# A change to a kernel

A Trainium2 kernel in raw Bass. Each change is traced through the code before it is run; then its result is given, and at the end why.

## The inputs

From the reference program:

~~~python
kernel_name = 'mk_gps_d2_gnn_r8_f0ffe3'
~~~

The reference program's inputs, by name, type and shape:

~~~text
x: float32 [3125, 512]
src: int32 [53125]
dst: int32 [53125]
edge_attr_32: float32 [53125, 32]
edge_attr_4: float32 [53125, 4]
L0_gnn_Wk: float32 [512, 512]
L0_gnn_bk: float32 [512]
L0_gnn_Wq: float32 [512, 512]
L0_gnn_bq: float32 [512]
L0_gnn_Wv: float32 [512, 512]
L0_gnn_bv: float32 [512]
L0_gnn_Wff: float32 [512, 512]
L0_gnn_bff: float32 [512]
L0_mix_qkv_w: float32 [1536, 512]
L0_mix_qkv_b: float32 [1536]
L0_mix_out_w: float32 [512, 512]
L0_mix_out_b: float32 [512]
L0_mix_ln_gamma: float32 [512]
L0_mix_ln_beta: float32 [512]
L0_ffn_Wg: float32 [512, 8]
L0_ffn_bg: float32 [8]
L0_ffn_W1: float32 [8, 512, 256]
L0_ffn_b1: float32 [8, 256]
L0_ffn_W2: float32 [8, 256, 512]
L0_ffn_b2: float32 [8, 512]
L1_gnn_W_pre0: float32 [128, 128]
L1_gnn_b_pre0: float32 [128]
L1_gnn_W_pre1: float32 [128, 128]
L1_gnn_W_nd0: float32 [128, 128]
L1_gnn_b_nd0: float32 [128]
L1_gnn_W_nd1: float32 [128, 128]
L1_gnn_W_g1: float32 [256, 256]
L1_gnn_b_g1: float32 [256]
L1_gnn_W_g2: float32 [256, 256]
L1_gnn_b_g2: float32 [256]
L1_gnn_W_f1: float32 [32, 32]
L1_gnn_W_f2: float32 [32, 512]
L1_gnn_W_s1: float32 [384, 32]
L1_gnn_W_s2: float32 [32, 512]
L1_gnn_W_o0: float32 [128, 128]
L1_gnn_b_o0: float32 [128]
L1_gnn_W_o1: float32 [128, 128]
L1_mix_W_qkv: float32 [1536, 512]
L1_mix_W_proj: float32 [512, 512]
L1_mix_b_proj: float32 [512]
L1_ffn_Wg: float32 [512, 16]
L1_ffn_bg: float32 [16]
L1_ffn_We: float32 [16, 512, 512]
L1_ffn_be: float32 [16, 512]
~~~

## The kernel

This version passes the check below. Parts that the changes do not touch are left out, as marked.

~~~python
from contextlib import ExitStack
import concourse.bass as bass
from concourse import mybir
F32 = mybir.dt.float32
I32 = mybir.dt.int32
I16 = mybir.dt.int16
BF16 = mybir.dt.bfloat16
F16 = mybir.dt.float16
ALU = mybir.AluOpType
ACT = mybir.ActivationFunctionType
AX = mybir.AxisListType.X
RMAX = bass.bass_isa.ReduceOp.max
P = 128
N = 3125
D = 512
NT = -(-N // P)
NP = NT * P
E = 53125
EU = 16
ET = -(-E // (P * EU)) * EU
EB = ET // EU
EH = EU // 2
U = 5
NB = NT // U
H = 8
DH = D // H
KC = D // P
ACCW = D + H
HW = D // 2 + H // 2
# ... lines 30 to 37 left out
HID = 32
STATS = 7
ST = (ET * P + NT * (P - 1)) // P
# ... lines 41 to 55 left out
DW = 3 * P + HID
SW = 3 * P + D
def need(eng, sem, value):
    if isinstance(value, int) and value <= 0:
        return
    eng.wait_ge(sem, value)
# ... lines 62 to 74 left out
class Stage:
    def __init__(self, nc, name):
        self.nc, self.name, self.ctx, self.sems = nc, name, ExitStack(), []
    def __enter__(self):
        self.ctx.__enter__()
        return self
    def __exit__(self, *a):
        if self.sems:
            self.nc.clear_and_free_semaphores(self.sems)
            self.nc.all_engine_barrier()
        return self.ctx.__exit__(*a)
    def sb(self, name, shape, dt=F32):
        return self.ctx.enter_context(self.nc.sbuf_tensor(f"{self.name}_{name}", shape, dt))
    def ps(self, name, shape, dt=F32):
        return self.ctx.enter_context(self.nc.psum_tensor(f"{self.name}_{name}", shape, dt))
    def sem(self, name):
        self.sems.append(self.nc.alloc_semaphore(name=f"{self.name}_{name}"))
        return self.sems[-1]
class Steps:
    def __init__(self, eng, sem, per_pass):
        self.eng, self.sem, self.per_pass, self.base, self.k = eng, sem, per_pass, 0, 0
# ... lines 96 to 104 left out
def norm_factors(vec, s_step, at, keep, tmp, eps=1e-5):
# ... lines 106 to 126 left out
def clear_sums(eng, s_z, zero, acc, width, k):
    rows = acc[1].rearrange("(p r) w -> p (r w)", p=P)
# ... lines 129 to 132 left out
def sort_keys(vec, s_k, s_key, s_cnt, s_member, sort, keep):
# ... lines 134 to 180 left out
    def rows(c):
# ... lines 182 to 204 left out
def front0(nc, io, keep):
    with Stage(nc, "f0") as s:
        sort = keep.sort
        s.sb("tables_tail", [P, 3 * ACCW + 10 * D - NT * D // 2])
        W = s.sb("w", [P, KC, 3 * D])
        bq, bkv = s.sb("bq", [P, KC]), s.sb("bkv", [P, 2, D])
        gamma, beta = s.sb("gamma", [P, KC]), s.sb("beta", [P, KC])
        half, upper = s.sb("half", [P, 2]), s.sb("upper", [P, P])
        ones, zeros = s.sb("ones", [P, P]), s.sb("zeros", [P, D])
        bias, xn, xnT, xhT, rows = keep.tables.bias, keep.tables.xn, keep.tables.xnT, keep.tables.xhT, keep.tables.rows
# ... lines 215 to 218 left out
        sort.groups, sort.zero = s.sb("groups", [P, NT]), s.sb("zero", [P, 1])
# ... lines 220 to 225 left out
        s_w, s_wm = [s.sem(f"weights{k}") for k in range(3)], [s.sem(f"mixer_weights{k}") for k in range(3)]
# ... lines 227 to 251 left out
        with nc.Block() as block:
# ... lines 253 to 500 left out
            def _(act):
# ... lines 502 to 549 left out
                def part(n, k):
# ... lines 551 to 575 left out
            def _(pe):
# ... lines 577 to 646 left out
                def sums(b, last):
# ... lines 648 to 681 left out
def attend0(nc, io, keep):
    with Stage(nc, "s0") as s:
        R, NL, T, VH = 12, 2, 3, H // 2
        MESSAGE, SUM, ADD, LEAD = 7, 8, 9, 4
        G = ST // 4
# ... lines 687 to 690 left out
        kv = s.sb("kv", [P, R, D + ACCW])
        line, ones1 = free[0:1, 5 * D:6 * D].bitcast(BF16).rearrange("p (k n) -> p k n", k=NL), s.sb("ones1", [1, P], BF16)
# ... lines 693 to 709 left out
        def half(t, k):
            return kv[:, t % R, D + HW * k:D + HW * (k + 1)]
        def weights(t, k):
            return half(t, k)[:, D // 2:HW]
        with nc.Block() as block:
            @block.sync
            def _(sp):
# ... lines 717 to 719 left out
                def line_in(q):
                    need(sp, s_bc, q - NL + 1)
                    sp.dma_start(line[:, q % NL, :], lines[q:q + 1, :]).then_inc(s_line[q % NL], 16)
# ... lines 723 to 725 left out
            def _(pool):
# ... lines 727 to 732 left out
                def message(t):
                    pool.wait_ge(s_exp, t // 4 + 1)
                    pool.wait_ge(s_g[t % R], 16 * (t // R + 1))
                    rows = half(t, 0)[:, 0:D // 2].rearrange("p (h d) -> p h d", h=VH)
                    pool.tensor_tensor(rows, rows, weights(t, 0).unsqueeze(2).broadcast_to([P, VH, DH]), ALU.mult).then_inc(s_first, 1)
# ... lines 738 to 745 left out
            def _(vec):
# ... lines 747 to 752 left out
                def product(t):
                    vec.wait_ge(s_g[t % R], 16 * (t // R + 1))
                    vec.wait_ge(s_mm, t + 1)
                    vec.tensor_tensor(kv[:, t % R, 0:D], pq[t % 2][:], kv[:, t % R, 0:D], ALU.mult).then_inc(s_prod, 1)
                def score(t):
                    vec.wait_ge(s_prod, t + 1)
                    need(vec, s_exp, t // 4 - 3)
                    vec.tensor_reduce(scores(t), by_head(kv[:, t % R, 0:D]), AX, ALU.add).then_inc(s_att, 1)
# ... lines 761 to 807 left out
            def _(act):
# ... lines 809 to 843 left out
                def message(t):
                    act.wait_ge(s_exp, t // 4 + 1)
                    act.wait_ge(s_g[t % R], 16 * (t // R + 1))
                    for h in range(VH):
                        rows = half(t, 1)[:, DH * h:DH * (h + 1)]
# ... lines 849 to 868 left out
            def _(pe):
                pe.wait_ge(s_const, 2)
                def spread(q):
                    pe.wait_ge(s_line[q % NL], 16 * (q // NL + 1))
                    need(pe, s_awayT, q)
                    pe.matmul(pd[:], ones1[:], line[:, q % NL, :], start=True, stop=True).then_inc(s_bc, 1)
# ... lines 875 to 887 left out
                def sums(t):
# ... lines 889 to 932 left out
def merge0(nc, io, keep):
    with Stage(nc, "g0") as s:
        W, w_out = s.sb("w", [P, KC, D]), s.sb("w_out", [P, KC, D])
# ... lines 936 to 940 left out
        s_w, s_extra, s_bias, s_res = s.sem("weights"), s.sem("output_biases"), s.sem("bias_sum"), s.sem("with_biases")
# ... lines 942 to 946 left out
        with nc.Block() as block:
# ... lines 948 to 960 left out
            def _(pool):
                pool.dma_start(extra[:, 0, :], io["b_res"][:, :]).then_inc(s_extra, 16)
                pool.dma_start(extra[:, 1, :], io["b_res2"][:, :]).then_inc(s_extra, 16)
                pool.wait_ge(s_extra, 32)
# ... lines 965 to 970 left out
            def _(vec):
                st = Steps(vec, s_st, 2)
                def norm_edges(i, j):
                    n = U * i + j
                    st.begin(n)
                    sums = keep.acc[:, n, :].rearrange("p (k c) -> p k c", k=2)
# ... lines 977 to 1011 left out
            def _(act):
                act.dma_start(w_out[:], io["w_out0"].rearrange("(c p) n -> p c n", p=P)).then_inc(s_w, 16)
                act.dma_start(W[:], io["w_ff"].rearrange("(c p) n -> p c n", p=P)).then_inc(s_w, 16)
# ... lines 1015 to 1039 left out
            def _(pe):
                def sums(i, j):
# ... lines 1042 to 1044 left out
                    head_sums(pe, q[:, j, :], keep.ksum, pn[n % 2]).then_inc(s_pn, 1)
# ... lines 1046 to 1053 left out
                turn_kv(pe, keep.kv, keep.ident, pk[1]).then_inc(s_kv, 1)
# ... lines 1055 to 1094 left out
def gates0(nc, io, keep):
    with Stage(nc, "r0") as s:
# ... lines 1097 to 1105 left out
        place, pick, part = s.sb("place", [P, NT, NX0]), s.sb("pick", [P, 2, NT, NX0]), s.sb("part", [P, 2, NT, NX0])
# ... lines 1107 to 1109 left out
        padded, rows = s.sb("padded", [P, NX0], I32), s.sb("rows", [P, 2, NT], I32)
        pos, row, tile = (s.sb(n, [P, 2, NT]) for n in ("pos", "row", "tile"))
        reached, owner = s.sb("reached", [1, XO, NX0]), s.sb("owner", [1, XO])
        with ExitStack() as early:
            xT = early.enter_context(nc.sbuf_tensor("r0_xT", [P, 2, KC, U * P], F32))
# ... lines 1115 to 1120 left out
        s_w, s_up, s_xn, s_tp, s_xT, s_l, s_lT, s_g, s_e, s_v = (s.sem(n) for n in (
            "weights", "constants", "normed", "transposed", "xT", "logits", "logitsT", "turned", "exps", "steps"))
# ... lines 1123 to 1306 left out
def experts0(nc, io, keep):
    with Stage(nc, "e0") as s:
        FC = QF // P
        RX, RY = 6, 4
        xrow, xT = s.sb("xrow", [P, RX, D]), s.sb("xT", [P, 2, D])
        pre, hid, hT = (s.sb(n, [P, 2, QF]) for n in ("pre", "hid", "hT"))
        y = s.sb("y", [P, RY, D])
        tp, py = ([s.ps(f"{n}{k}", [P, D]) for k in range(2)] for n in ("tp", "py"))
# ... lines 1315 to 1317 left out
        line, junk = s.sb("line", [P, 2, EH, P], I16), s.sb("junk", [P, 2, P])
        go, leads = s.sb("go", [P, 2, ET]), s.sb("leads", [P, ET], I32)
        s_low, s_cnt, s_lead, s_lead_out = (s.sem(n) for n in ("lower", "counts", "lead_steps", "leads_out"))
        s_line = [s.sem(f"line{k}") for k in range(2)]
        s_zero, s_z = s.sem("zero"), s.sem("sums_cleared")
        s_x, s_out = ([s.sem(f"{n}{k}") for k in range(r)] for n, r in (("gathered", RX), ("row_out", RY)))
        s_tp, s_xT, s_h, s_pre, s_hid, s_tg, s_hT, s_mm, s_y = (s.sem(n) for n in (
            "transposed", "xT", "hidden", "biased", "gelus", "gelusT", "hT", "products", "rows"))
        with nc.Block() as block:
            @block.sync
            def _(sp):
# ... lines 1329 to 1331 left out
                for n in range(XS):
# ... lines 1333 to 1336 left out
                    if n == 2 * EB + 1:
                        sp.wait_ge(s_lead, LEAD_STEPS)
                        sp.dma_start(io["lead_ix1"][:, :], leads[:]).then_inc(s_lead_out, 16)
# ... lines 1340 to 1344 left out
            def _(pool):
                pool.memset(zero[:], 0.0).then_inc(s_zero, 1)
                sources = io["src_lines"]
                def lines(b):
                    need(pool, s_cnt, EH * (b - 1))
                    mine = sources[EH * P * b:EH * P * (b + 1)].partition_broadcast(P)
                    pool.dma_start(line[:, b % 2].rearrange("p t n -> p (t n)"), mine).then_inc(s_line[b % 2], 16)
# ... lines 1352 to 1362 left out
            def _(vec):
                expert = []
                def first(n):
# ... lines 1366 to 1369 left out
                    vec.tensor_tensor(pre[:, n % 2, :], ph[n % 2][:, 0:QF], keep.b1[:, expert[n], :], ALU.add).then_inc(s_pre, 1)
# ... lines 1371 to 1382 left out
                for n in range(XS + 2):
# ... lines 1384 to 1391 left out
                    if n == 2 * EB:
                        vec.wait_ge(s_cnt, ET)
                        lead_rows(vec, s_lead, keep.src, count, spare, go, leads)
            @block.scalar
            def _(act):
                def turned(n):
                    act.wait_ge(s_tp, n + 1)
                    need(act, s_h, n - 1)
                    act.activation(xT[:, n % 2, :], tp[n % 2][:], ACT.Copy).then_inc(s_xT, 1)
                def gelu(n):
                    act.wait_ge(s_pre, n + 1)
# ... lines 1403 to 1417 left out
            def _(pe):
# ... lines 1419 to 1450 left out
                for n in range(XS + 2):
                    if n + 1 < XS:
                        turn(n + 1)
                    if n < XS:
                        hidden(n)
                    if 1 <= n <= XS:
# ... lines 1457 to 1465 stand in the diff
        w_s = s.sb("w_s", [P, 2, HID])
        xn = s.sb("xn", [P, U, D])
        xT = s.sb("xT", [P, 2, KC, GN])
# ... lines 1469 to 1475 stand in the diff
        s_w, s_wab = s.sem("weights"), s.sem("folded")
        s_xn, s_res, s_tp, s_xT, s_p0, s_p0T, s_pr, s_drow = (s.sem(n) for n in (
            "normed", "residual", "transposed", "xT", "scalars", "scalarsT", "projections", "destination_rows"))
        s_sq, s_sum, s_n1, s_g1, s_g1T, s_g2, s_g2T, s_x1, s_nd, s_row = (s.sem(n) for n in (
            "squares", "square_sums", "norms", "hidden", "hiddenT", "gates", "gatesT", "gated", "node_rows", "rows"))
        s_xout, s_rout = s.sem("xT_out"), s.sem("rows_out")
        RG = 2 * U
        back, tmp = s.sb("back", [P, RG, D]), s.sb("tmp", [P, 2, U])
        resid = s.sb("resid", [P, 2, NT])
        s_back = [s.sem(f"row_back{k}") for k in range(RG)]
# ... lines 1486 to 1493 stand in the diff
                sp.dma_start(w_s[:, 0], io["w_s1"][0:P, :]).then_inc(s_w, 16)
                sp.dma_start(w_s[:, 1], io["w_s1"][P:2 * P, :]).then_inc(s_w, 16)
# ... lines 1496 to 1498 left out
                by_s = io["srow"].rearrange("(t p) w -> p t w", p=P)
                by_d = io["drow"].rearrange("(t p) w -> p t w", p=P)
                sums = io["acc1"][0][0:NP, :].rearrange("(t p) w -> p t w", p=P)
                def body(i):
                    for j in range(U):
                        sp.wait_ge(s_xT, U * i + j + 1)
                        sp.dma_start(io["xhT"][U * i + j].rearrange("p (c n) -> p c n", c=KC), xT[:, i % 2, :, P * j:P * (j + 1)]).then_inc(s_xout, 16)
                    sp.wait_ge(s_drow, U * (i + 1))
                    sp.dma_start(by_d[:, U * i:U * (i + 1), :], drow[:]).then_inc(s_rout, 16)
# ... lines 1508 to 1516 stand in the diff
            def _(pool):
                def gathers(i):
# ... lines 1519 to 1529 left out
            def _(vec):
# ... lines 1531 to 1534 left out
                    vec.scalar_tensor_tensor(keep.X[:, n, :], back[:, 2 * (n % U) + k, :], keep.gates[:, k, n:n + 1], keep.X[:, n, :],
                                             ALU.mult, ALU.add).then_inc(s_a1 if k else s_a0, 1)
                def factors(i):
# ... lines 1538 to 1545 stand in the diff
                        if 1 <= j <= U:
                            add(n - 1, 1)
                        if j >= 2:
                            vec.wait_ge(s_a1, n - 1)
                            vec.bn_stats(keep.stats[:, n - 2, :], keep.X[:, n - 2, :]).then_inc(s_stats, 1)
                    vec.wait_ge(s_stats, U * (i + 1))
                    norm_factors(vec, s_v, NORM * i, factors(i), tmp)
                def inverse_roots(i):
                    nodes = slice(U * i, U * (i + 1))
# ... lines 1555 to 1566 left out
                def square_sums(i):
                    vec.wait_ge(s_sq, i + 1)
                    vec.tensor_tensor(sq[:, 0, :], sq[:, 0, :], sq[:, 1, :], ALU.add).then_inc(s_sum, 1)
                    vec.wait_ge(s_sum, 2 * i + 1)
                    vec.tensor_tensor(sq[:, 0, :], sq[:, 0, :], sq[:, 2, :], ALU.add).then_inc(s_sum, 1)
                def node_row(i, j):
# ... lines 1573 to 1588 stand in the diff
                        vec.wait_ge(s_v, NORM * (i + 2))
                        normed(i + 1)
                    if i + 2 < NB:
                        back_rows(i + 2)
                    vec.wait_ge(s_g2T, 4 * (i + 1))
                    need(vec, s_nd, U * i)
                    vec.tensor_tensor(gated[:], xT[:, i % 2, 1:4, :], g2[:, 1, :].unsqueeze(1).broadcast_to([P, 3, GN]),
# ... lines 1596 to 1605 left out
            def _(act):
# ... lines 1607 to 1613 left out
                def turned(i):
# ... lines 1615 to 1622 left out
                    act.activation(sq[:], xT[:, i % 2, 1:4, :], ACT.Square).then_inc(s_sq, 1)
# ... lines 1624 to 1640 left out
                def body(i):
# ... lines 1642 to 1652 left out
                    for j in range(U):
                        act.wait_ge(s_pr, U * i + j + 1)
                        act.activation(drow[:, j, :], pr[j % 2][:, 0:DW], ACT.Copy).then_inc(s_drow, 1)
# ... lines 1656 to 1670 left out
            def _(pe):
# ... lines 1672 to 1680 left out
                def scalars(i):
                    pe.wait_ge(s_xT, U * (i + 1))
                    need(pe, s_row, U * i)
                    for h in range(2):
                        pe.matmul(pr[h][:, 0:HW], w_pre0[:], xT[:, i % 2, 0, HW * h:HW * (h + 1)], start=True, stop=True).then_inc(s_p0, 1)
                def hidden(i):
                    need(pe, s_g2T, 4 * i)
                    for k in range(4):
                        f, h = k // 2, k % 2
                        half = slice(HW * h, HW * (h + 1))
                        pe.matmul(pg[k][:, 0:HW], w_g1[:, 0, P * f:P * (f + 1)], xT[:, i % 2, 0, half], start=True, stop=False)
                        if k == 0:
# ... lines 1693 to 1698 stand in the diff
                        if j >= 2:
                            pe.wait_ge(s_drow, n - 1)
                        cols = slice(P * j, P * (j + 1))
                        for c in range(3):
                            pe.matmul(pr[j % 2][:, P * c:P * (c + 1)], xT[:, i % 2, 1 + c, cols], w_pre1[:], start=True, stop=True)
                        pe.matmul(pr[j % 2][:, 3 * P:DW], p0[:, cols], w_s[:, 0, :], start=True, stop=True).then_inc(s_pr, 1)
                def gates(i):
                    pe.wait_ge(s_g1T, 4 * (i + 1))
                    for k in range(4):
                        f, h = k // 2, k % 2
                        half = slice(HW * h, HW * (h + 1))
                        pe.matmul(pg[k][:, 0:HW], w_g2[:, 0, P * f:P * (f + 1)], g1[:, 0, half], start=True, stop=False)
                        pe.matmul(pg[k][:, 0:HW], w_g2[:, 1, P * f:P * (f + 1)], g1[:, 1, half], start=False, stop=True).then_inc(s_g2, 1)
                def sources(i):
                    pe.wait_ge(s_x1, i + 1)
                    pe.wait_ge(s_drow, U * (i + 1))
                    for j in range(U):
# ... lines 1716 to 1718 left out
                        cols = slice(P * j, P * (j + 1))
                        pe.matmul(pr[j % 2][:, 0:P], g2[:, 0, cols], w_nd0[:], start=True, stop=True)
                        for c in range(3):
                            ins = pe.matmul(pr[j % 2][:, P * (c + 1):P * (c + 2)], gated[:, c, cols], w_nd1[:], start=True, stop=True)
# ... lines 1723 to 1729 stand in the diff
                    destinations(i)
                    gates(i)
                    if i + 1 < NB:
                        turns(i + 1)
                    sources(i)
def edges1(nc, io, keep):
    with Stage(nc, "m1") as s:
        S, R, B = 12, 4, 4
# ... lines 1738 to 1757 stand in the diff
        w = s.sb("w", [P, 2, D])
        xs, xd = s.sb("xs", [P, 2, D]), s.sb("xd", [P, 2, 3 * P])
        dot = s.sb("dot", [P, 2, P])
# ... lines 1761 to 1768 stand in the diff
        s_add = [s.sem(f"added{k}") for k in range(R)]
# ... lines 1770 to 1776 stand in the diff
        s_two, s_pq, s_pn, s_po, s_turn, s_kw = (s.sem(n) for n in (
            "ones", "query_products", "head_sums", "output_products", "kv_turned", "folded"))
        s_px, s_q, s_key, s_val, s_kvs, s_kv = (s.sem(n) for n in (
            "mixer_products", "queries", "keys", "values", "kv_sums", "kv"))
# ... lines 1781 to 1792 left out
        with nc.Block() as block:
            @block.sync
            def _(sp):
                def line_in(g):
                    need(sp, s_same, g - G + 1)
                    mine = io["src_lines"][BW * g:BW * (g + 1)].partition_broadcast(P)
                    sp.dma_start(line[:, g % G].rearrange("p t n -> p (t n)"), mine).then_inc(s_line[g % G], 16)
                def attributes(b):
                    need(sp, s_h, EU // B * (b - 1))
                    sp.dma_start(attr[:, b % 2, :], io["attr"][b]).then_inc(s_attr[b % 2], 16)
                def node_in(m, h):
                    if m < NT:
                        need(sp, s_px, PX * (m - 2) + 2)
                    else:
                        sp.wait_ge(s_px, PX * (min(m - 2, NT - 1)) + 2)
# ... lines 1808 to 1832 stand in the diff
            def _(pool):
                def gather(b, k):
                    t = EU * b + k
                    need(pool, s_msg, t - S + 1)
                    need(pool, s_h, 4 * b + k // 4 - 1)
                    for n, row, table in ((0, drow[:, k % SD, :], io["drow"]), (1, srow[:, (EU * b + k) % S, :], io["srow"])):
                        pool.indirect_dma_start(
                            row, None, table,
                            bass.IndirectOffsetOnAxis(ap=ig[:, n, t:t + 1], axis=0),
                        ).then_inc(s_g[t % S], 16)
                def scatter(b, k):
# ... lines 1844 to 1847 left out
                    pool.indirect_dma_start(
                        io["acc1"][k % NACC], bass.IndirectOffsetOnAxis(ap=il[:, t:t + 1], axis=0),
                        out[:, k % R, :], None, compute_op=ALU.add,
                    ).then_inc(s_add[k % R], 16)
                def body(b):
                    for k in range(EU):
                        if there := at(b, k + GATHER):
# ... lines 1855 to 1864 stand in the diff
                scatter(EB - 1, EU - 2)
                scatter(EB - 1, EU - 1)
                for r in range(R):
# ... lines 1868 to 1878 stand in the diff
                vec.wait_ge(s_pre, 2)
                st = Steps(vec, s_st, DV)
                def pair(b, k):
                    vec.wait_ge(s_g[(EU * b + k) % S], 32 * ((EU * b + k) // S + 1))
                    vectors = drow[:, k % SD, 0:3 * P]
                    vec.tensor_tensor(vectors, vectors, srow[:, (EU * b + k) % S, 0:3 * P], ALU.mult).then_inc(s_prod, 1)
# ... lines 1885 to 1949 left out
                def by_heads():
                    vec.wait_ge(s_half, 16)
                    vec.wait_ge(s_two, 2)
                    vec.wait_ge(s_kvs, 2 * NT + 1)
# ... lines 1954 to 1964 left out
                def kv_sums(n, part):
                    chunks, width = (slice(0, 3), 3) if part == 0 else (slice(3, KC), 1)
                    vec.wait_ge(s_px, PX * n + 3 + part)
                    vec.wait_ge(s_kvs, 2 * n + part + 1)
                    vec.tensor_tensor(kvs[:, chunks, :], kvs[:, chunks, :],
# ... lines 1970 to 1975 stand in the diff
                def body(b):
                    for k in range(EU):
# ... lines 1978 to 1983 left out
                for b in range(EB):
                    body(b)
                residual(NT - 1)
# ... lines 1987 to 2003 stand in the diff
                    need(act, s_msg, t - 1)
                    act.activation(xs[:, par, :], srow[:, (EU * b + k) % S, 3 * P:SW], ACT.Copy, scale=sh[:, t, 0:1])
                    for c in range(3):
                        ins = act.activation(xd[:, par, P * c:P * (c + 1)], srow[:, (EU * b + k) % S, P * (4 + c):P * (5 + c)], ACT.Copy,
                                             scale=sh[:, t, 1 + c:2 + c])
# ... lines 2009 to 2029 left out
                def away_from(q, a):
                    if a == 0:
                        act.wait_ge(s_line[q % G], 16 * (q // G + 1))
# ... lines 2033 to 2040 left out
                def rows(b, k):
# ... lines 2042 to 2045 left out
                def mixer(b, k):
                    h, j = slot(b, k)
                    n = kv_node(h)
                    if n is not None and j == 6:
                        act.wait_ge(s_px, PX * n + 2)
                        act.wait_ge(s_val, n + 1)
                        act.activation(val[:, :, 0:P], px[:].rearrange("p (c n) -> p c n", c=KC), ACT.Copy).then_inc(s_val, 1)
# ... lines 2053 to 2093 left out
            def _(pe):
                pe.wait_ge(s_pre, 2)
                def inner(b, k):
# ... lines 2097 to 2100 left out
                    for c in range(3):
                        ins = pe.matmul(pip[:, P * (k % B):P * (k % B + 1)], drow[:, k % SD, P * c:P * (c + 1)], keep.ident[:],
                                        start=c == 0, stop=c == 2)
                    ins.then_inc(s_ip, 1)
                def mixer(b, k):
                    h, j = slot(b, k)
                    n = kv_node(h)
# ... lines 2108 to 2114 stand in the diff
                    if n is not None and j in (4, 5):
                        if j == 4:
                            pe.wait_ge(s_key, n + 1)
                        rows(n, (2 * (j - 4), 2 * (j - 4) + 1), 2 * D)
                    if n is not None and j == 7:
                        pe.wait_ge(s_val, n + 2)
                        for c in range(3):
                            ins = pe.matmul(px[:, (P + 1) * c:(P + 1) * (c + 1)], key[:, P * c:P * (c + 1)], val[:, c, :],
# ... lines 2123 to 2125 left out
                    if n is not None and j == 0:
                        pe.wait_ge(s_kvs, 2 * n + 2)
                        pe.matmul(px[:, 0:P + 1], key[:, 3 * P:D], val[:, 3, :], start=True, stop=True).then_inc(s_px, 1)
                    if h == FOLD and j == 2:
                        pe.wait_ge(s_kv, 2)
                        turn_kv(pe, kvs, keep.ident, px).then_inc(s_turn, 1)
                    if h == FOLD and j >= 4:
                        c = j - 4
                        if c == 0:
                            pe.wait_ge(s_wp, 16)
# ... lines 2136 to 2141 left out
                def rows(n, chunks, first):
# ... lines 2143 to 2147 left out
                def query(n, j):
# ... lines 2149 to 2166 left out
                    elif j == 5:
                        pe.wait_ge(s_rq, n + 1)
                        if n == 0:
                            pe.wait_ge(s_heads, 16)
# ... lines 2171 to 2173 left out
                    elif j in (6, 7):
                        if j == 6:
                            if n == 0:
                                pe.wait_ge(s_extra, 16)
                                pe.wait_ge(s_two, 2)
# ... lines 2179 to 2184 left out
                def hidden(b, k):
# ... lines 2186 to 2188 left out
                    for n in range(B):
                        rows = slice(HID * n, HID * (n + 1))
# ... lines 2191 to 2197 left out
                def weights(b, k):
# ... lines 2199 to 2203 left out
                    pe.matmul(pwf[k % 2][:], hid[turned, par, P:2 * P], w_f2[turned, :], start=True, stop=True).then_inc(s_wm, 1)
                def sums(b, k):
# ... lines 2206 to 2230 left out
def merge1(nc, io, keep):
    with Stage(nc, "g1") as s:
# ... lines 2233 to 2235 left out
        s_w = s.sem("weights")
# ... lines 2237 to 2239 left out
        with nc.Block() as block:
            @block.sync
            def _(sp):
                def body(i):
                    for j in range(U):
                        n = U * i + j
                        need(sp, s_ta, n - U + 1)
                        rows = bass.ds(n * P, P)
                        sp.dma_start(a0[:, j, :], io["acc1"][0][rows, :]).then_inc(s_in[j], 16)
                        sp.dma_start(a1[:, j, :], io["acc1"][1][rows, :]).then_inc(s_in[j], 16)
# ... lines 2250 to 2318 left out
def route1(nc, io, keep):
    with Stage(nc, "r1") as s:
        xn, xT = s.sb("xn", [P, U, D]), s.sb("xT", [P, U, D])
        sums = s.sb("sums", [P, NT, KC])
        wg, bg, order = s.sb("wg", [P, KC, NX1]), s.sb("bg", [P, NX1]), s.sb("order", [P, NX1])
# ... lines 2324 to 2326 left out
        s_w, s_f, s_xn, s_tp, s_xT, s_sum, s_mean, s_l, s_st, s_e = (s.sem(n) for n in (
            "weights", "valid_factors", "normed", "transposed", "xT", "sums", "mean", "logits", "steps", "exps"))
        s_out = [s.sem(f"xT_out{j}") for j in range(U)]
        with nc.Block() as block:
            @block.sync
            def _(sp):
# ... lines 2333 to 2335 left out
                def body(i):
                    for j in range(U):
                        sp.wait_ge(s_xT, U * i + j + 1)
                        sp.dma_start(io["xhT"][U * i + j], xT[:, j, :]).then_inc(s_out[j], 16)
# ... lines 2340 to 2343 left out
            def _(act):
                def body(i):
                    for j in range(U):
# ... lines 2347 to 2350 left out
                        act.activation(xT[:, j, :], tp[j % 2][:], ACT.Copy).then_inc(s_xT, 1)
# ... lines 2352 to 2355 left out
            def _(vec):
                vec.tensor_tensor(keep.rstd[:], keep.rstd[:], keep.valid[:], ALU.mult).then_inc(s_f, 1)
                vec.wait_ge(s_f, 1)
                def body(i):
# ... lines 2360 to 2364 left out
                    for j in range(U):
                        n = U * i + j
                        vec.wait_ge(s_xT, n + 1)
                        vec.tensor_reduce(sums[:, n, :], xT[:, j, :].rearrange("p (c n) -> p c n", c=KC), AX, ALU.add).then_inc(s_sum, 1)
# ... lines 2369 to 2416 left out
def linear1(nc, io, keep):
    with Stage(nc, "l1") as s:
        W, be = s.sb("w", [P, KC, D]), s.sb("be", [P, D])
        xT, y, out = s.sb("xT", [P, U, D]), s.sb("y", [P, U, D]), s.sb("out", [P, U, D])
        pout = [s.ps(f"pout{k}", [P, D]) for k in range(U)]
        s_w, s_mm, s_y, s_o = s.sem("weights"), s.sem("products"), s.sem("biased"), s.sem("rows")
        s_x = [s.sem(f"xT_in{j}") for j in range(U)]
        s_out = [s.sem(f"out{j}") for j in range(U)]
        with nc.Block() as block:
            @block.sync
            def _(sp):
                e = sp.value_load(keep.expert[0:1, 0:1], min_val=0, max_val=NX1 - 1)
                sp.dma_start(W[:], io["we"][bass.ds(e, 1)].rearrange("a (c p) n -> p (a c) n", p=P)).then_inc(s_w, 16)
                sp.dma_start(be[:], io["be"][bass.ds(e, 1)].rearrange("a n -> (a n)").partition_broadcast(P)).then_inc(s_w, 16)
                def body(i):
                    for j in range(U):
                        n = U * i + j
                        need(sp, s_mm, n - U + 1)
                        sp.dma_start(xT[:, j, :], io["xhT"][n]).then_inc(s_x[j], 16)
# ... lines 2436 to 2463 left out
            def _(act):
                def body(i):
                    for j in range(U):
                        n = U * i + j
                        act.wait_ge(s_o, n + 1)
                        rows = N - P * (NT - 1) if last_tile(n) else P
                        act.dma_start(io["out"][bass.ds(P * n, rows), :], out[0:rows, j, :]).then_inc(s_out[j], 16)
# ... lines 2471 to 2473 left out
class Kept:
    pass
def program(nc, io, stop=99):
    with Stage(nc, "keep") as s:
        keep = Kept()
        keep.acc = s.sb("x", [P, NT, ACCW])
        keep.X = keep.acc[:, :, 0:D]
        keep.ident = s.sb("ident", [P, P])
        keep.stats = s.sb("stats", [P, NT, 6])
        keep.mean, keep.rstd, keep.rstd2 = (s.sb(n, [P, NT]) for n in ("mean", "rstd", "rstd2"))
        keep.valid = s.sb("valid", [P, NT])
        keep.src = s.sb("src", [P, ET])
        todo = [stop]
        def run(stage, *more):
            todo[0] -= 1
            if todo[0] >= 0:
                stage(nc, io, keep, *more)
        with Stage(nc, "keep0") as s0:
            keep.kv, keep.ksum = s0.sb("kv", [P, KC, P]), s0.sb("ksum", [P, KC, P])
            keep.slot, keep.loc, keep.owner = s0.sb("slot", [P, ST, 2], I32), s0.sb("loc", [P, ST]), s0.sb("owner", [1, ST], I32)
            keep.sort = Kept()
            with ExitStack() as early:
                keep.sort.rec = early.enter_context(nc.sbuf_tensor("sort_rec", [P, ET, 2], I32))
                keep.sort.key, keep.sort.idx, keep.sort.hi, keep.sort.lane = (
                    early.enter_context(nc.sbuf_tensor(f"sort_{n}", [P, ET], I32)) for n in ("key", "idx", "hi", "lane"))
                keep.sort.group, keep.sort.pos = (early.enter_context(nc.sbuf_tensor(f"sort_{n}", [P, ET], F32)) for n in ("group", "pos"))
            keep.free = s0.sb("free", [P, ST * H])
            with Stage(nc, "queries") as s1:
# ... lines 2502 to 2507 left out
                with ExitStack() as early:
                    keep.tables.bias, keep.tables.xn, keep.tables.xnT, keep.tables.xhT, keep.tables.rows = (
                        early.enter_context(nc.sbuf_tensor(f"tables_{n}", [P, k, w], F32)) for n, k, w in (
                            ("bias", 3, D), ("xn", 2, D), ("xnT", 3, D), ("xhT", 2, D), ("rows", 3, ACCW)))
                keep.Qlow = s1.sb("q_low", [P, NT, D], BF16)
                run(front0)
                run(attend0)
            run(merge0)
        run(norm_rows, "n0")
        with Stage(nc, "routes") as s1:
            keep.gates, keep.pos = s1.sb("gates", [P, 2, NT]), s1.sb("pos", [P, 2, NT], I32)
            with Stage(nc, "keep2") as s2:
                keep.w1, keep.w2 = s2.sb("w1", [P, NX0, KC, QF]), s2.sb("w2", [P, NX0, QF // P, D])
                keep.b1, keep.b2 = s2.sb("b1", [P, NX0, QF]), s2.sb("b2", [P, NX0, D])
# ... lines 2522 to 2532 stand in the diff
            run(route1)
            run(linear1)
        return keep
def layouts(a, np):
    f = np.float32
    pad = ET * P - E
# ... lines 2539 to 2546 left out
    order = np.concatenate([np.arange(P), (P + np.arange(D - P).reshape(P, 3).T).reshape(-1)])
# ... lines 2548 to 2623 left out
def tensors(nc, arrays):
    io = {name: nc.dram_tensor(f"in_{name}", v.shape, mybir.dt.from_np(v.dtype), kind="ExternalInput").ap()
          for name, v in arrays.items()}
    for name, shape in SCRATCH.items():
        io[name] = nc.dram_tensor(f"mid_{name}", shape, F32, kind="Internal").ap()
    io["acc1"] = [nc.dram_tensor(f"mid_acc1{k}", [ACCR, D], F32, kind="Internal").ap() for k in range(NACC)]
    io["loc_l"] = nc.dram_tensor("mid_loc_l", [ST, P], BF16, kind="Internal").ap()
    io["slots"] = nc.dram_tensor("mid_slots", [P * ST, 2], I32, kind="Internal").ap()
    io["lead_ix1"] = nc.dram_tensor("mid_lead_ix1", [P, ET], I32, kind="Internal").ap()
# ... lines 2633 to 2644 left out
~~~

## The check

Each version is built for the chip and then run in the instruction-level simulator with its race detector on. The run must end, and the outputs must be finite and agree with the reference within bounds. A version can fail by a data race, a semaphore race, a deadlock, NaN or inf, wrong values, a read of memory that it has not written, or a refusal by the build. The simulator fills memory that was never written with NaN and refuses most reads of bytes that still belong to an earlier tile.

## Change 1, to the kernel above

~~~diff
--- before.py
+++ after.py
@@ -1457,9 +1457,20 @@
                         turn_hidden(n - 1)
                     if n >= 2:
                         output(n - 2)
+def allocate_ahead(nc, s):
+    a = Kept()
+    a.w_c, a.w_s2, a.w_f2, a.w_f1 = s.sb("w_c", [P, HID]), s.sb("w_s2", [P, D]), s.sb("w_f2", [P, D]), s.sb("w_f1", [P, HID])
+    a.sh, a.W = s.sb("sh", [P, ET, 4]), s.sb("w_mix", [P, KC, 3 * D])
+    a.ig, a.il = s.sb("ig", [P, 2, ET], I32), s.sb("il", [P, ET], I32)
+    a.line, a.attr = s.sb("line", [P, 4, 4, P], I16), s.sb("attr", [P, 2, D])
+    a.s_w, a.s_mixw, a.s_ix, a.s_sums = (nc.alloc_semaphore(name=f"ahead_{n}") for n in (
+        "edge_weights", "mixer_weights", "indices", "sums_begun"))
+    a.sems = [a.s_w, a.s_mixw, a.s_ix, a.s_sums]
+    return a
 def tables1(nc, io, keep):
     with Stage(nc, "t1") as s:
         GN, HW = U * P, U * P // 2
+        srow = s.sb("srow", [P, U, D])
         w_pre0, w_pre1, w_nd0, w_nd1 = (s.sb(n, [P, P]) for n in ("w_pre0", "w_pre1", "w_nd0", "w_nd1"))
         w_g1, w_g2 = s.sb("w_g1", [P, 2, 2 * P]), s.sb("w_g2", [P, 2, 2 * P])
         b_g, b_pre0, b_nd0 = s.sb("b_g", [P, 2, 2]), s.sb("b_pre0", [P, 1]), s.sb("b_nd0", [P, P])
@@ -1469,7 +1480,7 @@
         sq, gated = s.sb("sq", [P, 3, GN]), s.sb("gated", [P, 3, GN])
         n1, p0 = s.sb("n1", [P, GN]), s.sb("p0", [P, GN])
         g1, g2 = s.sb("g1", [P, 2, GN]), s.sb("g2", [P, 2, GN])
-        srow, drow = s.sb("srow", [P, U, D]), s.sb("drow", [P, U, DW])
+        drow = s.sb("drow", [P, U, DW])
         tp = [s.ps(f"tp{k}", [P, D]) for k in range(2)]
         pr = [s.ps(f"pr{k}", [P, D]) for k in range(2)]
         pg = [s.ps(f"pg{k}", [P, D]) for k in range(4)]
@@ -1486,8 +1497,9 @@
         s_a0, s_a1, s_stats, s_v, s_r = (s.sem(n) for n in (
             "first_added", "second_added", "stats", "norm_steps", "roots"))
         NORM = STATS + 3
-        ROUT = 64
+        ROUT = 48
         LOADS = 11
+        ahead = keep.ahead
         with nc.Block() as block:
             @block.sync
             def _(sp):
@@ -1508,9 +1520,27 @@
                     sp.dma_start(by_s[:, U * i:U * (i + 1), 0:3 * P], drow[:, :, 0:3 * P]).then_inc(s_rout, 16)
                     sp.wait_ge(s_row, U * (i + 1))
                     sp.dma_start(by_s[:, U * i:U * (i + 1), 3 * P:SW], srow[:]).then_inc(s_rout, 16)
-                    sp.dma_start(sums[:, U * i:U * (i + 1), :], srow[:]).then_inc(s_rout, 16)
+                    sp.dma_start(sums[:, U * i:U * (i + 1), :], srow[:]).then_inc(ahead.s_sums, 16)
+                def edge_weights(k):
+                    if k == 0:
+                        sp.dma_start(ahead.ig[:].rearrange("p k t -> p (k t)"), io["gather_ix"][:, :]).then_inc(ahead.s_ix, 16)
+                        sp.dma_start(ahead.il[:], io["lead_ix1"][:, :]).then_inc(ahead.s_ix, 16)
+                        sp.dma_start(ahead.w_c[:], io["w_s1"][2 * P:3 * P, :]).then_inc(ahead.s_w, 16)
+                        sp.dma_start(ahead.sh[:], io["sh"].rearrange("p (t k) -> p t k", k=4)).then_inc(ahead.s_w, 16)
+                    elif k == 1:
+                        for n in range(4):
+                            rows = slice(HID * n, HID * (n + 1))
+                            sp.dma_start(ahead.w_s2[rows, :], io["w_s2"][:, :]).then_inc(ahead.s_w, 16)
+                            sp.dma_start(ahead.w_f2[rows, :], io["w_f2"][:, :]).then_inc(ahead.s_w, 16)
+                            sp.dma_start(ahead.w_f1[rows, :], io["w_f1"][:, :]).then_inc(ahead.s_w, 16)
+                    elif k == 2:
+                        sp.dma_start(ahead.W[:], io["w_mix1"].rearrange("(c p) n -> p c n", p=P)).then_inc(ahead.s_mixw, 16)
                 for i in range(NB):
                     body(i)
+                    edge_weights(i - 1)
+                sp.wait_ge(ahead.s_ix, 32)
+                sp.wait_ge(ahead.s_w, 224)
+                sp.wait_ge(ahead.s_mixw, 16)
                 sp.wait_ge(s_xout, 16 * NT)
                 sp.wait_ge(s_rout, ROUT * NB)
             @block.gpsimd
@@ -1538,8 +1568,10 @@
                     g, nodes = Kept(), slice(U * i, U * (i + 1))
                     g.stats, g.mean, g.rstd = keep.stats[:, nodes, :], keep.mean[:, nodes], keep.rstd[:, nodes]
                     return g
-                def back_rows(i):
+                def back_rows(i, between=None):
                     for j in range(U + 2):
+                        if j == 4 and between:
+                            between(0)
                         n = U * i + j
                         if j < U:
                             add(n, 0)
@@ -1573,16 +1605,16 @@
                     vec.wait_ge(s_nd, U * i + j + 1)
                     if j == 0:
                         need(vec, s_rout, ROUT * i)
+                        need(vec, ahead.s_sums, 16 * i)
                     vec.tensor_tensor(srow[:, j, 0:P], pr[j % 2][:, 0:P], b_nd0[:], ALU.add)
                     vec.tensor_copy(srow[:, j, P:D], pr[j % 2][:, P:D]).then_inc(s_row, 1)
                 back_rows(0)
                 inverse_roots(0)
                 vec.wait_ge(s_v, NORM)
                 normed(0)
-                back_rows(1)
                 vec.wait_ge(s_w, 16 * LOADS)
                 vec.tensor_tensor(w_s[:, 0, :], w_s[:, 0, :], w_s[:, 1, :], ALU.add).then_inc(s_wab, 1)
-                square_sums(0)
+                back_rows(1, square_sums)
                 inverse_roots(1)
                 def body(i):
                     if i + 1 < NB:
@@ -1693,6 +1725,7 @@
                             pe.wait_ge(s_n1, i + 1)
                         pe.matmul(pg[k][:, 0:HW], w_g1[:, 1, P * f:P * (f + 1)], n1[:, half], start=False, stop=True).then_inc(s_g1, 1)
                 def destinations(i):
+                    pe.wait_ge(s_wab, 1)
                     pe.wait_ge(s_p0T, 2 * (i + 1))
                     for j in range(U):
                         n = U * i + j
@@ -1723,7 +1756,6 @@
                         ins.then_inc(s_nd, 1)
                 turns(0)
                 pe.wait_ge(s_w, 16 * LOADS)
-                pe.wait_ge(s_wab, 1)
                 for i in range(NB):
                     scalars(i)
                     hidden(i)
@@ -1738,20 +1770,18 @@
         SD = EH
         GATHER, PAIR = 10, 8
         BW = B * P
-        w_c, w_s2, w_f2 = s.sb("w_c", [P, HID]), s.sb("w_s2", [P, D]), s.sb("w_f2", [P, D])
-        sh = s.sb("sh", [P, ET, 4])
-        W, half = s.sb("w_mix", [P, KC, 3 * D]), s.sb("half", [P, 2])
+        ahead = keep.ahead
+        s.sems += ahead.sems
+        w_c, w_s2, w_f2, w_f1, sh, W, ig, il, line, attr = (
+            ahead.w_c, ahead.w_s2, ahead.w_f2, ahead.w_f1, ahead.sh, ahead.W, ahead.ig, ahead.il, ahead.line, ahead.attr)
+        half, xT, q, key = s.sb("half", [P, 2]), s.sb("xT", [P, 2, D]), s.sb("q", [P, D]), s.sb("key", [P, D])
         G, DH2 = 4, D // 2
         SLOTS, FOLD = EU // 2, NT + 1
-        xT, q, key = s.sb("xT", [P, 2, D]), s.sb("q", [P, D]), s.sb("key", [P, D])
         val, kvs = s.sb("val", [P, KC, P + 1]), keep.kv
         ksum, z = s.sb("ksum", [P, KC, H]), key[0:H, 0:P]
         two, extra = s.sb("two", [2, P]), s.sb("extra", [2, D])
         w_p, kvw, kvT = W[:, :, D:2 * D], W[:, :, 2 * D:3 * D], key
         heads = val[:].rearrange("p c n -> p (c n)")[0:H, 0:D]
-        ig, il = s.sb("ig", [P, 2, ET], I32), s.sb("il", [P, ET], I32)
-        w_f1, attr = s.sb("w_f1", [P, HID]), s.sb("attr", [P, 2, D])
-        line = s.sb("line", [P, G, B, P], I16)
         srow, drow = s.sb("srow", [P, S, SW]), s.sb("drow", [P, SD, DW])
         ipT, near = s.sb("ipT", [P, BW]), s.sb("near", [P, P])
         soft, hid = s.sb("soft", [P, 2 * P]), s.sb("hid", [P, 2, 2 * P])
@@ -1761,8 +1791,7 @@
         msg, same, out = s.sb("msg", [P, 2, D]), s.sb("same", [P, 2, B, P]), s.sb("out", [P, R, D])
         pip, ph, pm, px = s.ps("pip", [P, D]), s.ps("ph", [P, 2 * P]), s.ps("pm", [P, D]), s.ps("px", [P, D])
         pws, pwf = ([s.ps(f"{n}{k}", [P, D]) for k in range(2)] for n in ("pws", "pwf"))
-        s_w, s_pre = s.sem("weights"), s.sem("prepared")
-        s_ig, s_il = s.sem("gather_ix"), s.sem("lead_ix")
+        s_pre = s.sem("prepared")
         s_line, s_attr = ([s.sem(f"{n}{g}") for g in range(r)] for n, r in (("line", G), ("attributes", 2)))
         s_x = [s.sem(f"xT_in{k}") for k in range(2)]
         s_g = [s.sem(f"gathered{k}") for k in range(S)]
@@ -1770,7 +1799,7 @@
         s_prod, s_ip, s_ipT, s_h, s_soft, s_hid, s_wm, s_wf, s_w2, s_xs, s_st, s_away, s_same, s_msg, s_seg, s_row = (s.sem(n) for n in (
             "pair_products", "inner", "innerT", "hidden_sums", "soft_steps", "hidden", "weight_products", "factors", "edge_weights", "scaled",
             "steps", "distances", "same", "messages", "sums", "rows"))
-        s_mixw, s_half, s_extra, s_wp, s_heads = (s.sem(n) for n in ("mixer_weights", "half", "output_biases", "output_weights", "heads"))
+        s_half, s_extra, s_wp, s_heads = (s.sem(n) for n in ("half", "output_biases", "output_weights", "heads"))
         s_kvT, s_kvw, s_zq, s_rq, s_ps, s_qd, s_x1 = (s.sem(n) for n in (
             "kvT", "folded_weights", "normalizers", "inverses", "inverses_spread", "queries_divided", "x"))
         s_near = s.sem("receiver_sums")
@@ -1808,25 +1837,26 @@
                         need(sp, s_pq, m - 2 - NT + 1)
                     n, cols = m % NT, slice(DH2 * h, DH2 * (h + 1))
                     sp.dma_start(xT[:, m % 2, cols], io["xhT"][n][:, cols]).then_inc(s_x[m % 2], 16)
-                sp.dma_start(ig[:].rearrange("p k t -> p (k t)"), io["gather_ix"][:, :]).then_inc(s_ig, 16)
-                sp.dma_start(il[:], io["lead_ix1"][:, :]).then_inc(s_il, 16)
-                groups, ahead = ET // B, SLOTS // B
+                groups, per_slot = ET // B, SLOTS // B
                 for g in range(groups + G):
                     if g < groups:
                         line_in(g)
                         if g == 0:
                             attributes(0)
-                    h, part = g // ahead - 1, g % ahead
+                        if g == 1:
+                            sp.wait_ge(ahead.s_sums, 16 * NB)
+                            sp.dma_start(half[:], io["half"][:, :]).then_inc(s_half, 16)
+                    h, part = g // per_slot - 1, g % per_slot
                     if kv_node(h) is not None:
                         node_in(kv_node(h), part)
                     if q_node(h) is not None:
                         node_in(NT + q_node(h), part)
                     if g % 4 == 3 and g // 4 + 1 < EB:
                         attributes(g // 4 + 1)
-                    if g == ahead * (NT + 2) + 1:
+                    if g == per_slot * (NT + 2) + 1:
                         sp.wait_ge(s_px, PX * (NT - 1) + 1)
                         sp.dma_start(w_p, io["w_proj"].rearrange("(c p) n -> p c n", p=P)).then_inc(s_wp, 16)
-                    if g == ahead * (NT + 3) + 1:
+                    if g == per_slot * (NT + 3) + 1:
                         sp.wait_ge(s_px, PX * NT)
                         sp.dma_start(heads, io["heads"][:, :]).then_inc(s_heads, 16)
             @block.gpsimd
@@ -1855,10 +1885,10 @@
                             gather(*there)
                         if there := at(b, k - 3):
                             scatter(*there)
-                pool.wait_ge(s_ig, 16)
+                pool.wait_ge(ahead.s_ix, 32)
                 for k in range(GATHER):
                     gather(0, k)
-                pool.wait_ge(s_il, 16)
+                pool.wait_ge(ahead.s_sums, 16 * NB)
                 for b in range(EB):
                     body(b)
                 scatter(EB - 1, EU - 3)
@@ -1868,11 +1898,7 @@
                     pool.wait_ge(s_add[r], 16 * (ET // R))
             @block.vector
             def _(vec):
-                vec.memset(val[:, :, P:P + 1], 1.0).then_inc(s_val, 1)
-                vec.memset(two[:], 1.0).then_inc(s_two, 1)
-                vec.memset(ksum[:], 0.0).then_inc(s_two, 1)
-                vec.memset(kvs[:], 0.0).then_inc(s_kvs, 1)
-                vec.wait_ge(s_w, 224)
+                vec.wait_ge(ahead.s_w, 224)
                 vec.tensor_scalar(w_c[:], w_c[:], 1.0 / 3.0, None, ALU.mult).then_inc(s_pre, 1)
                 w_dot = w_f2[:, 3 * P:D]
                 vec.tensor_scalar(w_dot, w_dot, 3.0 ** -0.5, None, ALU.mult).then_inc(s_pre, 1)
@@ -1970,6 +1996,11 @@
                                       px[:, 0:width * (P + 1)].rearrange("p (c n) -> p c n", c=width), ALU.add).then_inc(s_kvs, 1)
                 for k in range(B):
                     pair(0, k)
+                vec.wait_ge(ahead.s_sums, 16 * NB)
+                vec.memset(val[:, :, P:P + 1], 1.0).then_inc(s_val, 1)
+                vec.memset(two[:], 1.0).then_inc(s_two, 1)
+                vec.memset(ksum[:], 0.0).then_inc(s_two, 1)
+                vec.memset(kvs[:], 0.0).then_inc(s_kvs, 1)
                 for k in range(B, PAIR):
                     pair(0, k)
                 hidden(0, 0)
@@ -1987,17 +2018,9 @@
                 vec.wait_ge(s_x1, NT)
             @block.scalar
             def _(act):
-                act.dma_start(w_c[:], io["w_s1"][2 * P:3 * P, :]).then_inc(s_w, 16)
-                for n in range(4):
-                    act.dma_start(w_s2[HID * n:HID * (n + 1), :], io["w_s2"][:, :]).then_inc(s_w, 16)
-                    act.dma_start(w_f2[HID * n:HID * (n + 1), :], io["w_f2"][:, :]).then_inc(s_w, 16)
-                    act.dma_start(w_f1[HID * n:HID * (n + 1), :], io["w_f1"][:, :]).then_inc(s_w, 16)
-                act.dma_start(sh[:], io["sh"].rearrange("p (t k) -> p t k", k=4)).then_inc(s_w, 16)
-                act.dma_start(W[:], io["w_mix1"].rearrange("(c p) n -> p c n", p=P)).then_inc(s_mixw, 16)
-                act.dma_start(half[:], io["half"][:, :]).then_inc(s_half, 16)
                 act.dma_start(extra[:], io["b_out1"][:, :]).then_inc(s_extra, 16)
                 act.preload_act_table_set("natural_log_exp_and_others")
-                act.wait_ge(s_w, 224)
+                act.wait_ge(ahead.s_w, 224)
                 def scaled(b, k):
                     t, par = EU * b + k, k % 2
                     act.wait_ge(s_g[(EU * b + k) % S], 32 * ((EU * b + k) // S + 1))
@@ -2108,7 +2131,7 @@
                     if n is not None and j in (1, 2):
                         if j == 1:
                             if n == 0:
-                                pe.wait_ge(s_mixw, 16)
+                                pe.wait_ge(ahead.s_mixw, 16)
                             pe.wait_ge(s_x[n % 2], 32 * (n // 2 + 1))
                             need(pe, s_kvs, 2 * n + 1 if n else 0)
                         rows(n, (2 * (j - 1), 2 * (j - 1) + 1), D)
@@ -2522,11 +2545,13 @@
                 keep.token_of, keep.expert_of = s2.sb("token_of", [P, XS], I32), s2.sb("expert_of", [1, XO], I32)
                 run(gates0)
                 run(experts0)
-            run(tables1)
-        with Stage(nc, "keep3") as s3:
-            keep.kv = s3.sb("kv", [P, KC, P + 1])
-            run(edges1)
-            run(merge1)
+            with Stage(nc, "ahead") as s2:
+                keep.ahead = allocate_ahead(nc, s2)
+                run(tables1)
+                with Stage(nc, "keep3") as s3:
+                    keep.kv = s3.sb("kv", [P, KC, P + 1])
+                    run(edges1)
+                    run(merge1)
         run(norm_rows, "n2")
         with Stage(nc, "keep4") as s4:
             keep.gate, keep.expert = s4.sb("gate", [P, 1]), s4.sb("expert", [P, 1], I32)
~~~

### Trace

1. The diff in order.
   - `allocate_ahead` creates ten buffers and four semaphores: `s_w`, `s_mixw`, `s_ix`, `s_sums`.
   - `tables1`: `srow` becomes the first allocation, and `ROUT` goes from 64 to 48.
   - SP there: the `sums` store counts on `ahead.s_sums`; `edge_weights` and three final waits are added.
   - Vector there: `back_rows` gets a callback, `node_row` a second wait, and the fold into `w_s` moves earlier.
   - PE there: the `s_wab` wait moves into `destinations`.
   - `edges1`: ten tensors come from `ahead`, and four local semaphores go.
   - SP there: `half` loads at g=1, and `ahead` becomes `per_slot`.
   - Pool, Vector and Activation there: waits renamed or replaced, a wait on `ahead.s_sums` new on Pool and Vector, four memsets moved, the weight DMAs removed.
   - `program`: tables1, edges1 and merge1 nest inside `ahead`, inside `routes`.

2. Sizes: NT=25, U=5, NB=5, ET=416, EB=26. The ahead block per partition: `w_c` 128, `w_s2` 2048, `w_f2` 2048, `w_f1` 128, `sh` 6656, `W` 24576, `ig` 3328, `il` 1664, `line` 4096, `attr` 4096. That is 48768 bytes.

3. Does tables1 still fit?
   - The keep stage holds 52000+512+600+300+100+1664 = 55176; routes holds 400.
   - tables1: `srow` 10240, four weights 2048, `w_g1`/`w_g2` 4096, biases 532, `w_s` 256, `xn` 10240, `xT` 20480, `sq`/`gated` 15360, `n1`/`p0` 5120, `g1`/`g2` 10240, `drow` 8320, `back` 20480, `tmp` and `resid` 240. That is 107652.
   - The sum is 55176+400+48768+107652 = 211996. The Trainium skill's SBUF page gives 224 KiB less 16 KiB of descriptor scratch, or about 208 KiB. About 800 bytes remain. Rounding each small tensor to 32 bytes would cost about 260, so the total stays below the limit. The builder's rounding is not printed.

4. edges1 in bytes, from its printed allocations: the block from `half` to `extra` takes 12952, `srow` 43008, `drow` 13312, `ipT` to `hid` 5632, `w` to `dot` 12288, `msg` to `out` 16384. That is 103576. With keep 55176, routes 400, ahead 48768 and kv 2064, the sum is 209984, about 2,800 short of the limit. The only real growth is the 400 bytes of routes. Lines 1781 to 1792 are unseen. merge1 now carries the ahead block too; its allocations are left out, and about 106 KB is free for them.

5. Do the preload counts agree? `edge_weights(i - 1)` gets k = -1, 0, 1, 2, 3. k=0 adds 32 to `s_ix` and 32 to `s_w`; k=1 adds 12×16=192 to `s_w`, reaching 224; k=2 adds 16 to `s_mixw`. The final waits ask 32, 224 and 16, which are full totals, so no partial mix of increments can meet them. edges1 asks the same totals. The destinations belong to the ahead stage and tables1 does not otherwise touch them.

6. Is `lead_ix1` written before the k=0 load? experts0 stores it with `s_lead_out`, one stage earlier. Its final wait lies in omitted lines; the stage clears that semaphore and then runs `all_engine_barrier`, and the old reader came after that same exit. Nothing printed writes it later.

7. `srow` reuse inside tables1. Per body `s_rout` now gets drow 16, first srow part 16, second part 16 = 48 = `ROUT`; `s_sums` gets 16. `node_row(i, 0)` waits 48i and 16i, so both readers of `srow` are covered: 0 and 0 for i=0, 96 and 32 for i=2, 192 and 64 for i=4. Could a later sums DMA help fill 16i? Sums store i is issued after `s_row` reaches U(i+1), which node_row only gives after 16i, so a single one is in flight. For `s_rout`, body i+1's stores follow `s_drow`; Activation's guard on `drow` is in omitted lines 1642 to 1652.

8. The last sums store may outlive tables1, since SP no longer waits for it. What does edges1 place on those 10240 bytes?
   - Offsets after the ahead block, rounding to 32: `kv` 0–2080, `half` to 2112, `xT` to 6208, `q` to 8256, `key` to 10304. `val` and everything later lie above.
   - `kv`: `vec.wait_ge(ahead.s_sums, 16 * NB)` precedes `vec.memset(kvs[:], 0.0)`.
   - `half`: the same wait on SP, at g=1, precedes its load.
   - `xT`: per_slot = 2, so h=-1 for g=0 and 1, and 0 from g=2. If `kv_node(-1)` named a node, g=0 would load `xT` early; its body is omitted. For the node indices it feeds (`node_in(m, h)`, xT slot m % 2) a slot of -1 is no node, and at g=1 the wait stands before the load anyway.
   - `q` and `key` are filled from mixer products, which PE makes only after `s_x`, hence after that SP wait.
   - `line`, `attr`, `ig` and `il` are in the ahead block. `extra` lies above `key`, so its early DMA is clear of the store.

9. In DRAM, the store writes `acc1[0]`; the scatters add into `acc1`. Pool waits `s_sums` at 80 before any body, so before any scatter. The gathers read `srow`/`drow` tables, all of whose stores are covered by `sp.wait_ge(s_rout, ROUT * NB)` = 240 = 5×48.

10. Startup of edges1: can it stall? Pool waits `s_ix` (already 32), then gathers 0 to 9. gather(0, 8) needs `s_h` ≥ 1, which needs inner products of pairs 0–3. Vector runs pairs 0–3 before its `s_sums` wait, and that wait depends only on an issued DMA. Nothing in this ring waits on the moved memsets: `s_val`, `s_kvs` and `s_two` serve the mixer and query steps. Their counts are unchanged, 1, 1 and 2. `s_pre` still gets its two increments after `s_w`.

11. The callback in tables1: `back_rows(1, square_sums)` calls `square_sums(0)` at j=4, which waits `s_sq` ≥ 1. That comes from Activation's `turned(0)`, fed by `turns(0)` on PE, which stands ahead of PE's `s_w` wait, fed in turn by `normed(0)`, already issued. Would Activation need something from the rest of back_rows(1) first? Its prologue is in omitted lines; the printed data dependencies hold no such cycle. `sq` and the adds' `X` and `back` are disjoint, and the two adds keep their own `s_sum` wait.

12. The moved `s_wab`: of the printed PE lines only `destinations` reads `w_s`, and its wait precedes that. Vector's fold waits all 11 loads first, needing nothing from PE.

13. Names and clearing: `ahead` is no longer rebound in SP's body, so the closure sees the object. `s.sems += ahead.sems` has edges1 clear them at its end, after every printed wait; tables1 does not clear them. The removed `s_w`, `s_ig`, `s_il` and `s_mixw` have all printed uses replaced.

14. No fault is established. The riskiest new access is the sums store still reading tables1's `srow` while edges1 reuses those bytes; the waits on `ahead.s_sums` at `16 * NB` on SP, Vector and Pool close it. The remaining doubts are the margin of about 800 bytes in tables1 and Activation's unseen prologue order against `square_sums(0)`. The forecast is a pass.

Verdict before the run: it passes the check (chance of passing: 81 in 100).

### Result

The version passed the check. It also gave the right result on a Trainium2 chip.

## Why change 1 passed

A near version failed with a data race:

~~~text
RaceCondition: Single-core race (core 0)
WRITE(m1_drow) without proper synchronization with prior op READ(t1_srow) that updates ahead_sums_begun to 80, but this WRITE only waited on ahead_sums_begun >= 64 since its last clear or decrement (962 increments before that are not counted). Both are SDMA packets (numbered per (queue, engine) ring, over the whole run, in the order their producers registered them): prior is packets on HWDGE queue of SP (qSPDynamicHW) engines 0,1,2,3,4,5,6,7,8,9,10,11,12,13,14,15 (#553 on engine 0); current is packets on SWDGE queue 0 (qPoolDynamic) engines 0,1,2,3,4,5,6,7,8,9,10,11,12,13,14,15 (#1031 on engin [cut]
[cut]
~~~

From that version to this one (the hunks that bear on the fault; one other is left out):

~~~diff
--- before.py
+++ after.py
@@ -1471,4 +1471,5 @@
     with Stage(nc, "t1") as s:
         GN, HW = U * P, U * P // 2
+        srow = s.sb("srow", [P, U, D])
         w_pre0, w_pre1, w_nd0, w_nd1 = (s.sb(n, [P, P]) for n in ("w_pre0", "w_pre1", "w_nd0", "w_nd1"))
         w_g1, w_g2 = s.sb("w_g1", [P, 2, 2 * P]), s.sb("w_g2", [P, 2, 2 * P])
@@ -1480,5 +1481,5 @@
         n1, p0 = s.sb("n1", [P, GN]), s.sb("p0", [P, GN])
         g1, g2 = s.sb("g1", [P, 2, GN]), s.sb("g2", [P, 2, GN])
-        srow, drow = s.sb("srow", [P, U, D]), s.sb("drow", [P, U, DW])
+        drow = s.sb("drow", [P, U, DW])
         tp = [s.ps(f"tp{k}", [P, D]) for k in range(2)]
         pr = [s.ps(f"pr{k}", [P, D]) for k in range(2)]
@@ -1844,4 +1844,7 @@
                         if g == 0:
                             attributes(0)
+                        if g == 1:
+                            sp.wait_ge(ahead.s_sums, 16 * NB)
+                            sp.dma_start(half[:], io["half"][:, :]).then_inc(s_half, 16)
                     h, part = g // per_slot - 1, g % per_slot
                     if kv_node(h) is not None:
@@ -1896,8 +1899,4 @@
             @block.vector
             def _(vec):
-                vec.memset(val[:, :, P:P + 1], 1.0).then_inc(s_val, 1)
-                vec.memset(two[:], 1.0).then_inc(s_two, 1)
-                vec.memset(ksum[:], 0.0).then_inc(s_two, 1)
-                vec.memset(kvs[:], 0.0).then_inc(s_kvs, 1)
                 vec.wait_ge(ahead.s_w, 224)
                 vec.tensor_scalar(w_c[:], w_c[:], 1.0 / 3.0, None, ALU.mult).then_inc(s_pre, 1)
@@ -1998,4 +1997,9 @@
                 for k in range(B):
                     pair(0, k)
+                vec.wait_ge(ahead.s_sums, 16 * NB)
+                vec.memset(val[:, :, P:P + 1], 1.0).then_inc(s_val, 1)
+                vec.memset(two[:], 1.0).then_inc(s_two, 1)
+                vec.memset(ksum[:], 0.0).then_inc(s_two, 1)
+                vec.memset(kvs[:], 0.0).then_inc(s_kvs, 1)
                 for k in range(B, PAIR):
                     pair(0, k)
@@ -2015,5 +2019,4 @@
             @block.scalar
             def _(act):
-                act.dma_start(half[:], io["half"][:, :]).then_inc(s_half, 16)
                 act.dma_start(extra[:], io["b_out1"][:, :]).then_inc(s_extra, 16)
                 act.preload_act_table_set("natural_log_exp_and_others")
~~~

The riskiest change is that `tables1` may end while its last `sums` store still reads `srow`: that store now counts on `ahead.s_sums`, and SP's closing waits omit it. `edges1` then reuses those bytes.

The near version shows the danger. There `srow` was allocated after `g1`, `g2`, about 68372 to 78612 bytes past the ahead block. In `edges1`, `drow` takes about 58024 to 71336 by the printed allocations, so slots 6 and 7 overlapped the old place, if the left-out hunk moves nothing. Pool issues `gather(0, k)` for ten k before `pool.wait_ge(ahead.s_sums, 16 * NB)`. The message names this pair: WRITE(m1_drow) against READ(t1_srow), with only 64 waited of 80. The 64 matches `need(vec, ahead.s_sums, 16 * i)` at i=4.

Now `srow = s.sb("srow", [P, U, D])` comes first, bytes 0 to 10240. Only `kv`, `half`, `xT`, `q` and `key` lie over it. Vector waits 80 before `vec.memset(kvs[:], 0.0)`, and SP waits 80 before loading `half` and `xT`. `q` and `key` follow from `xT` products; their writers are left out. The early gathers land beyond 10304.

The rule, from the message: reusing bytes that a DMA on another queue may still be reading needs that read known complete, here by a wait on the store's full count.

The trace in hindsight. Step 8 decided it: it placed 10240 bytes of `srow` under `kv` to `key` and found the waits for 80. No step of it fails in its conclusion, but step 14 credits Pool's wait too for the reused bytes: that wait comes after the early gathers and orders the scatters into `acc1`, while the printed guards of `srow`'s bytes are the waits on SP and Vector. The sums recount: 48768, 107652, 211996 with about 800 left, 103576, 209984 with about 2,800 left, and 48, 240, 224. Step 8 rested on the omitted body of `kv_node` and the unseen writers of `q` and `key`; steps 3 and 4 on unprinted rounding and left-out lines; step 11 on Activation's unseen prologue. The pass settles the space doubt for this build, and shows no stall or race in the simulator on those points.

To carry over. When a stage may end with a DMA still reading one of its buffers, lay that buffer's bytes over the next stage's allocations, and check that every first write there, early gathers included, follows a wait for the read's full count.
